# A change to a kernel

A Trainium2 kernel in raw Bass. Each change is traced through the code before it is run; then its result is given, and at the end why.

## The inputs

The reference program's inputs, by name, type and shape:

~~~text
x: float32 [12500, 256]
src: int32 [200000]
dst: int32 [200000]
L0_gnn_W_pre: float32 [256, 256]
L0_gnn_b_pre: float32 [256]
L0_gnn_W1: float32 [256, 256]
L0_gnn_b1: float32 [256]
L0_gnn_W2: float32 [256, 256]
L0_gnn_b2: float32 [256]
L0_gnn_W_post: float32 [256, 256]
L0_gnn_b_post: float32 [256]
L1_gnn_weight: float32 [256, 256]
L1_gnn_attn_l: float32 [4, 64]
L1_gnn_attn_r: float32 [4, 64]
~~~

## The kernel

This version passes the check below. Parts that the changes do not touch are left out, as marked.

~~~python
import concourse.bass as bass
from concourse import mybir
from contextlib import ExitStack
F32 = mybir.dt.float32
BF16 = mybir.dt.bfloat16
I32 = mybir.dt.int32
ALU = mybir.AluOpType
ACT = mybir.ActivationFunctionType
# ... lines 9 to 15 stand in the diff
GPI = 2 * HALF
# ... lines 17 to 22 stand in the diff
EPS = 1e-5
SLOPE = 0.01
def ceil(a, b):
    return -(-a // b)
def build_gnn(nc, x, src, dst, W_pre, b_pre, W1, b1, W2, b2, W_post, b_post, weight, attn_l,
              attn_r, out):
    N, D = x.shape
    E = src.shape[0]
    HEADS, DH = attn_l.shape
    KH = D // P
    TILES = ceil(N, P)
    LAST = N - (TILES - 1) * P
    NP = TILES * P
    ITERS = ceil(E, CPI * P)
    CHUNKS = ITERS * CPI
    GROUPS = ITERS * GPI
# ... lines 39 to 41 left out
    RAW = ceil(CHUNKS, P)
    XW = D + HEADS
    BATCHES = TILES // FB
# ... lines 45 to 52 stand in the diff
    drows = nc.dram_tensor("drows", (TILES, P), F32).ap()
    dst_row = dst.rearrange("(a e) -> a e", a=1)
    with ExitStack() as ctx:
        def sb(name, shape, dt=F32):
            return ctx.enter_context(nc.sbuf_tensor(name, shape, dt))
        def sem(name):
            return ctx.enter_context(nc.semaphore(name))
        acc = sb("acc", [P, KH, NP])
# ... lines 61 to 77 stand in the diff
        hbase_i = sb("hbase_i", [1, HALVES], I32)
        stage = sb("stage", [P, 1], I32)
# ... lines 80 to 83 left out
        bc_bc = sb("bc_bc", [P, D])
        bp_bc = sb("bp_bc", [P, D])
        b1c = sb("b1c", [P, KH])
        b2c = sb("b2c", [P, KH])
# ... lines 88 to 95 stand in the diff
        tmp = xin1[:, 0:D].rearrange("p (k n) -> p k n", k=KH)
        z = xin1[:, D:2 * D].rearrange("p (k n) -> p k n", k=KH)
# ... lines 98 to 100 left out
        rs = sb("rs", [P, 2, 4, FB])
        drs = accf[:, 0:3 * TILES].rearrange("p (a t) -> p a t", a=3)
# ... lines 103 to 116 stand in the diff
        sr = sb("sr", [P, 3, FB])
        RW = RAW * P
# ... lines 119 to 123 left out
        CB = CHUNKS + 2 * CPI
        relb = accf[:, 5 * RW:5 * RW + CB // 2].bitcast(BF16)
        iotaw = accf[:, 5 * RW + CB // 2:5 * RW + CB // 2 + DWIN * CPH]
        assert 5 * RW + CB // 2 + DWIN * CPH <= NP
        wtmp = Gf[:, 0:2 * KH * D]
        wpT = wtmp[:, 0:KH * D].rearrange("p (k d) -> p k d", k=KH)
        w1s = wtmp[:, KH * D:].rearrange("p (k d) -> p k d", k=KH)
        misc = Gf[:, 2 * KH * D:]
# ... lines 132 to 134 left out
        prod = misc[:, 4 * D + 8:4 * D + 8 + KH * 2 * D].rearrange("p (k a d) -> p k a d", k=KH, a=2)
        chk = misc[:, 8 * D + 8:8 * D + 8 + 2 * CHUNKS].rearrange("p (a c) -> p a c", a=2)
# ... lines 137 to 143 stand in the diff
        pA = [ctx.enter_context(nc.psum_tensor(f"pA{i}", [P, 512], F32)) for i in range(2)]
        pT = [ctx.enter_context(nc.psum_tensor(f"pT{i}", [P, 512], F32)) for i in range(2)]
        pX = ctx.enter_context(nc.psum_tensor("pX", [P, 512], F32))
        picked = (pA[0], pA[1], pX, pD)
# ... lines 148 to 150 left out
        s_const = sem("s_const")
# ... lines 152 to 165 left out
        d_sel = [sem(f"d_sel{s}") for s in range(RING)]
# ... lines 167 to 184 left out
        p_h = sem("p_h")
        p_hT = sem("p_hT")
# ... lines 187 to 192 stand in the diff
        p_w = [sem("p_w0"), sem("p_w1")]
        p_dve = sem("p_dve")
        g_in = [sem(f"g_in{s}") for s in range(SLOTS)]
        g_sel = [sem(f"g_sel{s}") for s in range(RING)]
        g_agg = sem("g_agg")
        g_add = sem("g_add")
        c_dbc = sem("c_dbc")
# ... lines 200 to 205 stand in the diff
        c1_w = sem("c1_w")
        c2_x = sem("c2_x")
# ... lines 208 to 220 left out
        w_T = sem("w_T")
# ... lines 222 to 243 left out
        LEFT = FULL + (REST > 0) - (ITERS - 2) * CPI
        def gathered(c, u, s):
            last = (ITERS // 2 - 1) * CPG + min(max(LEFT - s * CPG, 0), CPG)
            if isinstance(u, int) and u == ITERS // 2 - 1:
                return 16 * (c + 1) * last
            return u * (16 * CPG) + (c * last + CPG) * 16
        def cols(t):
            return bass.ds(t * P, P)
# ... lines 252 to 263 left out
        def _(sp):
# ... lines 265 to 279 left out
            sp.dma_start(bp_bc[:, :], b_post.rearrange("(a d) -> a d", a=1).to_broadcast([P, D])).then_inc(s_wload, 16)
            for a, w in enumerate((attn_r, attn_l)):
                sp.dma_start(attn[:, a, :], w.rearrange("(a h) d -> a (h d)", a=1).to_broadcast([P, D])).then_inc(s_wload, 16)
            with nc.allow_non_contiguous_dma(reason="three bias columns of 256 values"):
                for o, i in ((b1c[:, :], b1), (b2c[:, :], b2), (bpre_c, b_pre)):
                    sp.dma_start(o, i.rearrange("(k p) -> p k", p=P)).then_inc(s_bload, 16)
            def load_batch(n, b, tiles):
                sp.dma_start(xin[:, b, 0:tiles, :],
                             x[bass.ds(n * (FB * P), tiles * P), :].rearrange("(t p) d -> p t d", p=P))\
                  .then_inc(p_x[b], 16)
            def store_batch(n, b):
                sp.dma_start(tab1[bass.ds(n * (FB * P), FB * P), :].rearrange("(t p) d -> p t d", p=P),
                             tab[:, b, :, :]).then_inc(p_w[b], 16)
# ... lines 293 to 295 left out
            sp.dma_start(dscr.rearrange("t p -> (t p)").unsqueeze(0), deg[0:1, :]).then_inc(s_dout, 16)
            sp.wait_ge(s_dout, 16)
            sp.dma_start(degr, dscr).then_inc(s_din, 16)
            def sequence(i, loads):
                for b in range(2):
# ... lines 301 to 303 left out
                    sp.wait_ge(p_tab, i * (2 * FB) + FB * (b + 1))
# ... lines 305 to 314 left out
            def load_dinv(t):
                sp.dma_start(dbc[:, :], drows[bass.ds(t, 1), :].to_broadcast([P, P])).then_inc(c_dbc, 16)
            load_dinv(0)
            with sp.Fori(0, TILES - 1) as t:
# ... lines 319 to 329 stand in the diff
                sp.dma_start(xtab[cols(t), :], xo[:, 0:XW]).then_inc(c2_w, 16)
                sp.dma_start(ltab[cols(t), :], xo[:, XW:XW + HEADS]).then_inc(c2_w, 16)
            with sp.Fori(0, TILES - 2) as t:
# ... lines 333 to 335 left out
                sp.dma_start(xin[:, 0, 0, :], x[cols(t + 1), :]).then_inc(c2_x, 16)
# ... lines 337 to 344 left out
            def store_out(b, q, tiles):
                sp.dma_start(out[bass.ds(b * FB * P, tiles * P), :].rearrange("(t p) d -> p t d", p=P),
# ... lines 347 to 350 left out
            def load_windows(b, q):
                _, at = nc.values_load_multi_w_load_instructions(
                    tbase_i[0:1, bass.ds(b * FB, FB)], engines=[mybir.EngineType.SP], min_val=0,
                    max_val=TOP,
                    skip_runtime_bounds_check_because="bases are node numbers, held where windows fit")
                for f in range(FB):
                    sp.dma_start(win[:, q, f, :], xtab[bass.ds(at[f], WIN), :]).then_inc(f_win[q], 16)
# ... lines 358 to 385 left out
        def _(pool):
            pool.memset(ones[:, :], 1.0)
            pool.memset(ones_b[:, :], 1.0)
            pool.memset(ident[:, :], 0.0).then_inc(s_const, 1)
            pool.iota(iota[:, :], [[1, P]], base=0, channel_multiplier=0,
                      allow_small_or_imprecise_dtypes=True).then_inc(s_const, 1)
            pool.wait_ge(s_const, 2)
            pool.affine_select(out=ident[:, :], in_=ident[:, :], compare_op=ALU.not_equal, fill=1.0,
                               base=0, pattern=[[-1, P]], channel_multiplier=1).then_inc(s_const, 1)
            pool.iota(gchk[:, 1, :].rearrange("p (i g) -> p i g", g=GPI), [[P, ITERS], [0, GPI]],
                      base=(1 - LAG) * P, channel_multiplier=0,
                      allow_small_or_imprecise_dtypes=True).then_inc(s_gate, 1)
            pool.iota(iotaw, [[1, DWIN], [0, CPH]], base=0, channel_multiplier=0,
                      allow_small_or_imprecise_dtypes=True).then_inc(s_iota, 1)
            pool.memset(deg, 1.0).then_inc(s_ones, 1)
            def gather(to, table, index):
                return pool.indirect_dma_start(out=to, out_offset=None, in_=table,
                                               in_offset=bass.IndirectOffsetOnAxis(ap=index, axis=0))
# ... lines 404 to 411 left out
                            gather(lg[:, q, t, :], ltab, fst[:, q, 1, t:t + 1]).then_inc(f_in[q], 16)
            pool.wait_ge(s_flag, 1)
# ... lines 414 to 419 stand in the diff
                        pool.wait_ge(c1_w, 16 * TILES + 16)
                    for k in range(GROUPS):
                        s = k % SLOTS
                        if k >= SLOTS:
                            pool.wait_ge(g_agg, c * GROUPS + k - SLOTS + 1)
                        for j in range(CPG):
                            n = k * CPG + j
                            if n < FULL + (REST > 0):
                                gather(G[:, s * CPG + j, :], table, idx[:, n:n + 1]).then_inc(g_in[s], 16)
                attention_rows(True)
            with pool.Else():
                for c, table in enumerate((tab1, tab2)):
                    if c:
                        pool.wait_ge(c1_w, 16 * TILES + 16)
                    with pool.Fori(0, FULL + (REST > 0)) as k:
                        hold(pool, "pool", w_idx, k + (c * (FULL + (REST > 0)) + 1))
                        gather(G[:, 0, :], table, stage[:, 0:1]).then_inc(w_in, 16)
                attention_rows(False)
        @block.scalar
        def _(act):
            def relu_ln(o, i, b, m):
                return act.activation(o, i, ACT.Relu, bias=nrm[:, b, 1, m:m + 1], scale=nrm[:, b, 0, m:m + 1])
# ... lines 442 to 444 left out
            root(0, FB, p_var, p_sd, 1)
            act.wait_ge(s_degc, 1)
# ... lines 447 to 453 stand in the diff
                        if m % FB == 0:
                            act.wait_ge(p_ln, i * 2 + m // FB + 1)
                        relu_ln(h[:, m % 2, :], xin[:, m // FB, m % FB, :], m // FB, m % FB).then_inc(p_h, 1)
                    if 1 <= m <= 2 * FB:
# ... lines 458 to 470 stand in the diff
            with act.Fori(1, BATCHES // 2 - 1) as i:
# ... lines 472 to 476 left out
            act.sem_inc(c1_w, 16)
# ... lines 478 to 486 left out
            def tile_rest(c, t):
                T = t + c * TILES
# ... lines 489 to 496 stand in the diff
                else:
                    root(0, 1, c2_var, c2_sd, t + 1)
                    act.wait_ge(c2_ln, t + 1)
                    relu_ln(h[:, 0, :].rearrange("p (k n) -> p k n", k=KH), acc[:, :, cols(t)], 0, 0)\
                        .then_inc(c2_h, 1)
                    act.wait_ge(c2_hT, t + 1)
                    act.copy(hT[:, 0, :, :].rearrange("p k n -> p (k n)"), pT[0][:, 0:D]).then_inc(c2_hTc, 1)
                    act.wait_ge(c2_w, t * 32 + 32)
                    act.wait_ge(c2_px, t + 1)
                    act.copy(xo[:, :], pX[:, 0:D + 2 * HEADS]).then_inc(c2_xo, 1)
            def put_f(b, q):
                act.copy(fst[:, q, 0, :], fdst[:, bass.ds(b * FB, FB)])
                act.copy(fst[:, q, 1, :], idx[:, bass.ds(b * FB, FB)]).then_inc(f_idx[q], 1)
# ... lines 510 to 512 left out
            def selT_copies(b, q):
                for part in range(2):
                    n = (CPG, FB - CPG)[part] * P
                    act.wait_ge(f_T, b * 2 + part + 1)
                    act.copy(selT[q][part][:, 0:n], agg[part][0:WIN, 0:n]).then_inc(f_Tc, 1)
            def rows(j, q, first, last):
                b = 2 * j + q
                if not (last and q):
                    selT_copies(b + 1, 1 - q)
                if not first:
                    act.wait_ge(f_ob, b - 1)
                for f in range(FB):
                    act.wait_ge(f_rows, b * FB + f + 1)
                    act.copy(xg[:, q, f, :], picked[f % 4][:, 0:XW]).then_inc(f_x, 1)
                    if f == 2 and not (first and q == 0):
                        exps(b - 1)
                        if not (last and q):
# ... lines 530 to 554 left out
            with act.If(bad == 0):
                for c in range(2):
                    with act.Fori(0, TILES - LAG) as t:
# ... lines 558 to 565 left out
            with act.Else():
                for c in range(2):
                    C = FULL + (REST > 0)
                    act.copy(stage[:, 0:1], idx[:, 0:1]).then_inc(w_idx, 1)
                    with act.Fori(1, C) as k:
                        act.wait_ge(w_done, k + c * C)
                        act.copy(stage[:, 0:1], idx[:, bass.ds(k, 1)]).then_inc(w_idx, 1)
# ... lines 573 to 577 left out
        def _(pe):
            def transposes(to, of, last):
# ... lines 580 to 585 stand in the diff
                    ins = pe.matmul(to[:, 0:n], lhsT(k), w[:, k, :], start=(k == 0), stop=(k == KH - 1))
                ins.then_inc(last, 1)
            pe.wait_ge(s_const, 3)
            pe.wait_ge(s_rawf, 2)
            n = 0
            for f in (rawf_s, rawf_d):
                for k in range(0, RAW, 4):
# ... lines 593 to 595 left out
                    for m in range(w):
                        ins = pe.transpose(agg[n % 2][:, m * P:(m + 1) * P],
                                           f[:, (k + m) * P:(k + m + 1) * P], ident[:, :])
                    ins.then_inc(s_rawT, 1)
                    n += 1
            pe.wait_ge(s_rawc, n)
            pe.matmul(pX[:, 0:GROUPS], ones[0:1, :], dstT[0:1, 0:CHUNKS:CPG], start=True, stop=True)\
# ... lines 603 to 606 left out
            for k in range(KH):
                for m in range(KH):
                    ins = pe.transpose(pT[k][:, m * P:(m + 1) * P], wpre[:, m, k * P:(k + 1) * P], ident[:, :])
            ins.then_inc(s_wT, 1)
            pe.wait_ge(s_wTc, 1)
            pe.wait_ge(s_bload, 48)
            for m in range(KH):
                for k in range(KH):
                    ins = pe.matmul(pA[m][:, 0:D], wpT[:, k, m * P:(m + 1) * P], w1s[:, k, :],
                                    start=(k == 0), stop=(k == KH - 1))
            for k in range(KH):
                ins = pe.matmul(pD[:, 0:D], bpre_c[:, k:k + 1].to_broadcast([P, P]), w1s[:, k, :],
                                start=(k == 0), stop=(k == KH - 1))
            ins.then_inc(s_wc, 1)
            pe.wait_ge(s_flag, 1)
            bad = pe.value_load(flag_i[0:1, 0:1], min_val=0, max_val=1)
            with pe.If(bad == 0):
                with pe.Fori(0, HALVES // DEG) as u:
                    for n in range(DEG):
                        q = n % RING
                        pe.wait_ge(d_sel[q], u * (DEG // RING) + (n // RING + 1))
                        pe.wait_ge(d_add, u * DEG + (n + 1))
                        for j in range(CPH):
                            ins = pe.matmul(agg[q % 2][0:1, 0:DWIN], ones_b[:, 0:1], selb[:, q, :, j],
                                            start=(j == 0), stop=(j == CPH - 1))
                        ins.then_inc(d_agg, 1)
            pe.wait_ge(s_din, 16)
            pe.transpose(pX[:, 0:TILES], degr, ident[0:TILES, 0:TILES]).then_inc(s_degT, 1)
            pe.wait_ge(s_dinv, 1)
# ... lines 636 to 642 stand in the diff
                    if 1 <= m <= 2 * FB:
# ... lines 644 to 653 stand in the diff
            pe.wait_ge(p_acc, TILES)
            def project(c, t):
                pe.wait_ge(c_z, t + (c * TILES + 2))
                dense(pA[0], lambda k: z[:, k, :], (Wp if c else W2s)[:, :, :], c_a)
# ... lines 658 to 664 stand in the diff
            def attention(c, t):
                if c:
                    pe.wait_ge(c2_hTc, t + 1)
                    dense(pX, lambda k: hT[:, 0, k, :], Wx[:, :, :], c2_px)
            def consume(c, t):
                for step in (project, turn, attention):
                    step(c, t)
            def group(c, i, r, g, u):
                s = 2 * r + g // HALF
                if g % HALF == 0:
                    pe.wait_ge(g_sel[s], u + staged(c, s))
                pe.wait_ge(g_in[r * GPI + g], gathered(c, u, r * GPI + g))
# ... lines 677 to 686 stand in the diff
                for part in range(2):
# ... lines 688 to 695 stand in the diff
                if not (last and q):
                    transpose_sel(b + 1, j + q, 1 - q)
                pe.wait_ge(f_Tc, b * 2 + 2)
                pe.wait_ge(f_win[q], j * (16 * FB) + 16 * FB)
                for f in range(FB):
                    before = f - 2 if f < 3 else f - 3
                    pe.wait_ge(f_x, b * FB + (before + 4))
                    pe.matmul(picked[f % 4][:, 0:XW], selT[q][f // CPG][:, (f % CPG) * P:(f % CPG + 1) * P],
# ... lines 704 to 710 stand in the diff
                                order[g](c, i - LAG)
                            if g < GPI:
                                group(c, i, r, g, u)
                    iterations(pe, iteration, True)
                    for step, t in ((project, 2), (turn, 2), (project, 1), (attention, 2), (turn, 1), (attention, 1)):
                        step(c, TILES - t)
# ... lines 717 to 724 left out
            with pe.Else():
                for c in range(2):
# ... lines 727 to 733 stand in the diff
        def _(dve):
            class Chain:
                def __init__(self, sem, at=0):
                    self.sem, self.at = sem, at
                def __call__(self, ins, more=0, apart=False):
                    self.at += 1
                    ins.then_inc(self.sem, 1)
# ... lines 741 to 743 left out
                        dve.wait_ge(self.sem, self.at + more)
            link = Chain(s_dve)
# ... lines 746 to 751 stand in the diff
            n = 0
            for which in range(2):
                for k in range(0, RAW, 4):
                    w = min(min(4, RAW - k) * P, CHUNKS - k * P)
                    dve.wait_ge(s_rawT, n + 1)
                    to = dstT if which else idx
                    dve.tensor_copy(to[:, k * P:k * P + w], agg[n % 2][:, 0:w]).then_inc(s_rawc, 1)
# ... lines 759 to 762 left out
            link(dve.tensor_scalar(base_bc[:, :], pX[:, 0:GROUPS], float(TOP), None, ALU.min))
            link(dve.tensor_copy(base_i[0:1, :], base_bc[0:1, :]))
            relv = rel[:, 0:CHUNKS].rearrange("p (g j) -> p g j", j=CPG)
            link(dve.tensor_tensor(relv, dstT[:, 0:CHUNKS].rearrange("p (g j) -> p g j", j=CPG),
                                   base_bc[:, :].unsqueeze(2).to_broadcast([P, GROUPS, CPG]), ALU.subtract))
            relv = relb[:, 0:CHUNKS].rearrange("p (g j) -> p g j", j=CPH)
            link(dve.tensor_tensor(relv, dstT[:, 0:CHUNKS].rearrange("p (g j) -> p g j", j=CPH),
                                   base_bc[:, 0:GROUPS:HALF].unsqueeze(2).to_broadcast([P, HALVES, CPH]),
                                   ALU.subtract))
            link(dve.tensor_copy(hbase_i[0:1, :], base_bc[0:1, 0:GROUPS:HALF]))
            link(dve.tensor_copy(tbase_i[0:1, :].rearrange("p (g j) -> p g j", j=CPG),
                                 base_bc[0:1, 0:ceil(TILES, CPG)].unsqueeze(2).to_broadcast([1, ceil(TILES, CPG), CPG])))
            for a, (r, last) in enumerate(((rel, WIN - 1), (relb, DWIN - 1))):
                link(dve.scalar_tensor_tensor(out=chk[:, a, :], in0=r[:, 0:CHUNKS], scalar=float(last),
                                              in1=r[:, 0:CHUNKS], op0=ALU.subtract, op1=ALU.mult))
            link(dve.tensor_tensor(chk[:, 0, :], chk[:, 0, :], chk[:, 1, :], ALU.max))
            if CHUNKS > FULL + (REST > 0):
                link(dve.memset(chk[:, 0, FULL + (REST > 0):], 0.0))
            if REST:
                assert REST % 32 == 0
# ... lines 783 to 787 left out
            link(dve.tensor_reduce(fsum[:, 1:2], gchk[:, 0, 0:ceil(E, CPG * P)], axis=AX.X, op=ALU.add))
            dve.tensor_tensor(fsum[:, 4:5], fsum[:, 0:1], fsum[:, 1:2], ALU.add).then_inc(s_viol, 1)
            dve.wait_ge(s_vsum, 1)
            dve.tensor_scalar(flag_i[0:1, 0:1], pX[0:1, 0:1], 0.0, None, ALU.is_gt).then_inc(s_flag, 1)
            for r in (rel, relb):
# ... lines 793 to 798 left out
            for k in range(KH):
                ins = dve.tensor_copy(wpT[:, k, :], pT[k][:, 0:D])
            ins.then_inc(s_wTc, 1)
            dve.wait_ge(s_flag, 1)
            bad = dve.value_load(flag_i[0:1, 0:1], min_val=0, max_val=1)
            def polish(to, r, v, t, step):
                step(dve.tensor_tensor(t, r, r, ALU.mult))
                step(dve.tensor_tensor(t, t, v, ALU.mult))
                step(dve.tensor_scalar(t, t, -0.5, 1.5, ALU.mult, ALU.add))
                step(dve.tensor_tensor(to, r, t, ALU.mult))
            def variance(b, n, var):
                dve.tensor_scalar(rs[:, b, 0, 0:n], mv[:, b, 0:n, 1], EPS, None, ALU.add).then_inc(var, 1)
            def rstd(b, n, sd, at, link, last):
# ... lines 812 to 814 left out
                dve.scalar_tensor_tensor(out=nrm[:, b, 1, 0:n], in0=mv[:, b, 0:n, 0], scalar=-1.0,
                                         in1=nrm[:, b, 0, 0:n], op0=ALU.mult, op1=ALU.mult).then_inc(last, 1)
            def moments(b, tiles, of, chain, more):
                for m in tiles:
                    for k in range(KH):
                        ins = dve.bn_stats(stats[:, m, k, :], of(m, k))
                chain(ins, more, apart=True)
                for m in tiles:
                    ins = dve.bn_aggr(mv[:, b, m, :], stats[:, m, :, :])
                return ins
            def of_batch(b):
                return lambda m, k: xin[:, b, m, k * P:(k + 1) * P]
            PAIRS = [range(m, min(m + 2, FB)) for m in range(0, FB, 2)]
            dve.wait_ge(p_x[0], 16)
            chain = Chain(p_dve)
            for pair in PAIRS:
                ins = moments(0, pair, of_batch(0), chain, 0)
            chain(ins)
            variance(0, FB, p_var)
            rstd(0, FB, p_sd, 1, chain, p_ln)
            assert chain.at == 10
            dve.wait_ge(s_wc, 1)
            for m in range(KH):
                dve.tensor_copy(Wc[:, m, :], pA[m][:, 0:D])
            dve.tensor_copy(bc_bc[:, :], pD[:, 0:D])
            for k in range(KH):
                for a in range(2):
                    ins = dve.tensor_tensor(prod[:, k, a, :], Wx[:, k, 0:D], attn[:, a, :], ALU.mult)
            link(ins)
            for k in range(KH):
                for a in range(2):
                    o = D + a * HEADS
                    ins = dve.tensor_reduce(Wx[:, k, o:o + HEADS],
                                            prod[:, k, a, :].rearrange("p (h d) -> p h d", h=HEADS),
                                            axis=AX.X, op=ALU.add)
            ins.then_inc(s_wcc, 1)
# ... lines 851 to 860 stand in the diff
                    max_val=TOP,
                    skip_runtime_bounds_check_because="bases are node numbers, held where windows fit")
                return values
            with dve.If(bad == 0):
                def select_b(k, q):
                    dve.tensor_tensor(selb[:, q, :, :],
                                      relb[:, bass.ds(k * CPH, CPH)].unsqueeze(1).to_broadcast([P, DWIN, CPH]),
                                      iotab[:, :, :], ALU.is_equal).then_inc(d_sel[q], 1)
                for q in range(RING):
                    select_b(q, q)
                dve.sem_inc(d_add, 2)
                with dve.Fori(0, HALVES // DEG) as u:
                    for n in range(DEG):
                        q = n % RING
                        if q == 0:
                            at = windows(u * DEG + n, RING, hbase_i)
                        dve.wait_ge(d_agg, u * DEG + (n + 1))
                        dve.wait_ge(d_add, u * DEG + (n + 2))
                        dve.tensor_tensor(acc[0:1, 1, bass.ds(at[q], DWIN)], acc[0:1, 1, bass.ds(at[q], DWIN)],
                                          agg[q % 2][0:1, 0:DWIN], ALU.add).then_inc(d_add, 1)
                        select_b(u * DEG + (n + RING), q)
                dve.wait_ge(d_add, HALVES + 2)
            with dve.Else():
                with dve.Fori(0, E) as e:
                    n = dve.value_load(dst_row[0:1, bass.ds(e, 1)], min_val=0, max_val=N - 1)
                    dve.tensor_scalar(acc[0:1, 1, bass.ds(n, 1)], acc[0:1, 1, bass.ds(n, 1)], 1.0, None, ALU.add)\
# ... lines 887 to 892 left out
            link(dve.reciprocal(drs[:, 1, :], drs[:, 1, :]))
            polish(dinv[:, :], drs[:, 1, :], drs[:, 0, :], drs[:, 2, :], link)
# ... lines 895 to 911 stand in the diff
                    for b, at in ((1, 0), (0, 9)):
                        if b == 0 and last:
                            continue
                        if m == at:
                            dve.wait_ge(p_x[b], 16 * i + (16 if b else 32) + (16 if b and last else 0))
                        if at <= m < at + len(PAIRS):
                            ins = moments(b, PAIRS[m - at], of_batch(b), chain, more)
                            if m == at + len(PAIRS) - 1:
                                chain(ins, more)
# ... lines 921 to 923 left out
                assert chain.at == (10 if last else 20)
# ... lines 925 to 928 left out
            def scaled(c, t):
                T = t + c * TILES
                dve.wait_ge(c_dbc, T * 16 + 16)
# ... lines 932 to 940 stand in the diff
                    chain(dve.tensor_tensor(tsb[:, 0, :], xin[:, 0, 0, :], bp_bc[:, :], ALU.add), more)
                    dve.wait_ge(c_a, T + 1)
                    chain(dve.tensor_tensor(acc[:, :, cols(t)],
                                            pA[0][:, 0:D].rearrange("p (k n) -> p k n", k=KH),
                                            tsb[:, 0, :].rearrange("p (k n) -> p k n", k=KH), ALU.add), more)
                    dve.sem_inc(c2_x1, 1)
                    chain(moments(0, range(1), lambda m, k: acc[:, k, cols(t)], chain, more), more)
                    variance(0, 1, c2_var)
# ... lines 949 to 957 stand in the diff
                more = j * 16
                for q in range(2):
# ... lines 960 to 965 left out
                    chain(dve.tensor_tensor(sm[:, 0, :, :], xg[:, q, :, D:XW], lg[:, q, :, :], ALU.add), more)
                    chain(dve.scalar_tensor_tensor(out=sm[:, 1, :, :], in0=sm[:, 0, :, :], scalar=SLOPE,
                                                   in1=sm[:, 0, :, :], op0=ALU.mult, op1=ALU.max), more)
                    chain(dve.tensor_reduce(sr[:, 0, :], sm[:, 1, :, :], axis=AX.X, op=ALU.max), more)
                    dve.tensor_tensor(sm[:, 2, :, :], sm[:, 1, :, :],
                                      sr[:, 0, :].unsqueeze(2).to_broadcast([P, FB, HEADS]), ALU.subtract)\
                       .then_inc(f_sh, 1)
                    if fast and not last:
# ... lines 974 to 976 left out
                    chain(dve.tensor_reduce(sr[:, 1, :], sm[:, 3, :, :], axis=AX.X, op=ALU.add), more)
                    chain(dve.reciprocal(sr[:, 2, :], sr[:, 1, :]), more)
                    chain(dve.tensor_tensor(sm[:, 4, :, :], sm[:, 3, :, :],
                                            sr[:, 2, :].unsqueeze(2).to_broadcast([P, FB, HEADS]), ALU.mult), more)
                    chain(dve.tensor_tensor(wt.rearrange("p f (h d) -> p f h d", h=HEADS),
                                            xg[:, q, :, 0:D].rearrange("p f (h d) -> p f h d", h=HEADS),
                                            sm[:, 4, :, :].unsqueeze(3).to_broadcast([P, FB, HEADS, DH]), ALU.mult), more)
                    chain(dve.tensor_reduce(att[:, :, :], wt[:, :, :].rearrange("p f (h d) -> p f d h", h=HEADS),
                                            axis=AX.X, op=ALU.add), more)
                    if not first:
                        dve.wait_ge(f_out[q], 16 * j)
                    for k in range(KH):
                        ins = dve.tensor_tensor(
                            ob[:, q, :, k * P:(k + 1) * P].rearrange("p f (r d) -> p f r d", d=DH),
                            acc[:, k, bass.ds(b * (FB * P), FB * P)].rearrange("p (f r d) -> p f r d", f=FB, d=DH),
                            att[:, :, :].unsqueeze(2).to_broadcast([P, FB, P // DH, DH]), ALU.add)
                    ins.then_inc(f_ob, 1)
                assert chain.at == 16
            with dve.If(bad == 0):
                dve.sem_inc(g_add, 2)
                for c in range(2):
                    if c:
                        dve.wait_ge(c1_acc, TILES)
                    for q in range(2):
                        select(sel, 0, q, q, g_sel[q])
                    def iteration(i, r, consuming, u=0):
                        if consuming:
                            dve.wait_ge(g_add, i * GPI + (c * GROUPS + 2))
                            scaled(c, i - LAG)
                        at = windows(i * GPI, GPI)
                        for g in range(GPI):
                            if g % HALF == 0:
# ... lines 1009 to 1014 stand in the diff
                            dve.wait_ge(g_add, n + 2)
                            dve.tensor_tensor(acc[:, :, bass.ds(at[g], WIN)], acc[:, :, bass.ds(at[g], WIN)],
                                              agg[g % 2][:, 0:KH * WIN].rearrange("p (k n) -> p k n", k=KH),
# ... lines 1018 to 1026 stand in the diff
                select_f(2, 0)
                attend(0, True, True)
# ... lines 1029 to 1031 left out
            with dve.Else():
                C = FULL + (REST > 0)
                for c in range(2):
                    if c:
                        dve.wait_ge(c1_acc, TILES)
                    def edges(k, n):
                        dve.wait_ge(w_T, k + (c * C + 1))
                        dve.tensor_copy(tmp[:, :, :], pT[0][:, 0:D].rearrange("p (k n) -> p k n", k=KH))\
                           .then_inc(w_c, 1)
                        hold(dve, "dve", w_c, k + (c * C + 1))
                        with dve.Fori(0, n) as j:
                            d = dve.value_load(dst_row[0:1, bass.ds(k * P + j, 1)], min_val=0, max_val=N - 1)
                            dve.tensor_tensor(acc[:, :, bass.ds(d, 1)], acc[:, :, bass.ds(d, 1)],
                                              tmp[:, :, bass.ds(j, 1)], ALU.add).then_inc(w_add, 1)
# ... lines 1046 to 1048 left out
                        edges(k, P)
                    if REST:
# ... lines 1051 to 1056 stand in the diff
                    attend(j, False, False)
_INS = ["x", "src", "dst", "L0_gnn_W_pre", "L0_gnn_b_pre", "L0_gnn_W1", "L0_gnn_b1", "L0_gnn_W2",
        "L0_gnn_b2", "L0_gnn_W_post", "L0_gnn_b_post", "L1_gnn_weight", "L1_gnn_attn_l",
        "L1_gnn_attn_r"]
def kernel(**inputs):
# ... lines 1062 to 1067 left out
    for name in _INS:
        a = _np.ascontiguousarray(inputs[name])
        arrays[f"in_{name}_dram"] = a
        args.append(nc.dram_tensor(f"in_{name}_dram", a.shape, _mybir.dt.from_np(a.dtype), kind="ExternalInput").ap())
    args.append(nc.dram_tensor("out_0_dram", inputs["x"].shape, F32, kind="ExternalOutput").ap())
# ... lines 1073 to 1075 left out
~~~

## The check

Each version is built for the chip and then run in the instruction-level simulator with its race detector on. The run must end, and the outputs must be finite and agree with the reference within bounds. A version can fail by a data race, a semaphore race, a deadlock, NaN or inf, wrong values, a read of memory that it has not written, or a refusal by the build. The simulator fills memory that was never written with NaN and refuses most reads of bytes that still belong to an earlier tile.

## Change 1, to the kernel above

~~~diff
--- before.py
+++ after.py
@@ -9,7 +9,7 @@
 AX = mybir.AxisListType
 P = 128
 CPG = 4
-WIN = 80
+WIN = 48
 DWIN = 80
 DEG = 28
 HALF = 2
@@ -17,6 +17,7 @@
 CPH = CPG * HALF
 CPI = 2 * CPH
 RING = 4
+PIECES = 3
 SLOTS = 2 * GPI
 LAG = 2
 FB = 7
@@ -45,8 +46,9 @@
     TOP = NP - max(WIN, DWIN)
     assert TILES % (2 * FB) == 0 and ITERS == TILES and KH == 2 and HEADS * DH == D
     assert HALVES % DEG == 0 and DEG % RING == 0 and RAW * P >= CHUNKS and GROUPS <= 512 and ITERS % 2 == 0 and LAG == 2
-    tab1 = nc.dram_tensor("tab1", (NP, D), F32).ap()
-    tab2 = nc.dram_tensor("tab2", (NP, D), F32).ap()
+    PW = PIECES * D
+    tab1 = nc.dram_tensor("tab1", (NP, PW), BF16).ap()
+    tab2 = nc.dram_tensor("tab2", (NP, PW), BF16).ap()
     xtab = nc.dram_tensor("xtab", (NP, XW), F32).ap()
     ltab = nc.dram_tensor("ltab", (NP, HEADS), F32).ap()
     dscr = nc.dram_tensor("dscr", (TILES, P), F32).ap()
@@ -61,17 +63,22 @@
         accf = acc[:, :, :].rearrange("p h n -> p (h n)")
         idx = sb("idx", [P, CHUNKS + CPI], I32)
         fdst = sb("fdst", [P, TILES], I32)
-        rel = sb("rel", [P, CHUNKS + CPI])
+        rel = sb("rel", [P, CHUNKS + CPI], BF16)
         base_i = sb("base_i", [1, GROUPS], I32)
         base_bc = sb("base_bc", [P, GROUPS])
         iota = sb("iota", [P, P])
         ident = sb("ident", [P, P])
+        ident_b = sb("ident_b", [P, P], BF16)
         ones = sb("ones", [P, P])
         ones_b = sb("ones_b", [P, P], BF16)
         dinv = sb("dinv", [P, TILES])
-        G = sb("G", [P, RING * CPH, D])
-        sel = sb("sel", [P, RING * CPH, WIN])
-        selb = sel[:, :, :].rearrange("p j w -> p (j w)")[:, 0:RING * CPH * DWIN // 2].bitcast(BF16)\
+        G = sb("G", [P, RING * CPH, PW], BF16)
+        GF = RING * CPH * PW // 2
+        Gf = G[:, :, :].rearrange("p j d -> p (j d)").bitcast(F32)
+        sel = sb("sel", [P, RING, WIN, CPH], BF16)
+        self_ = sel[:, :, :, :].rearrange("p s w j -> p (s w j)")[:, 0:2 * FB * WIN]\
+            .rearrange("p (f w) -> p f w", w=WIN)
+        selb = Gf[:, GF - RING * CPH * DWIN // 2:GF].bitcast(BF16)\
             .rearrange("p (s w j) -> p s w j", s=RING, j=CPH)
         iotab = sb("iotab", [P, DWIN, CPH], BF16)
         tbase_i = sb("tbase_i", [1, ceil(TILES, CPG) * CPG], I32)
@@ -88,8 +95,9 @@
         xin = sb("xin", [P, 2, FB, D])
         h = sb("h", [P, 2, D])
         hT = sb("hT", [P, 2, KH, P])
-        tsb = sb("tsb", [P, 2, D])
-        tab = sb("tab", [P, 2, FB, D])
+        tsb = sb("tsb", [P, 4, D])
+        tab = Gf[:, 0:2 * FB * PW // 2].bitcast(BF16).rearrange("p (b f d) -> p b f d", b=2, f=FB)
+        tabs = sb("tabs", [P, PW], BF16)
         drow = sb("drow", [P, P])
         dbc = sb("dbc", [P, P])
         xin1 = xin[:, 1, :, :].rearrange("p t d -> p (t d)")
@@ -103,14 +111,13 @@
         degr = accf[0:TILES, 4 * TILES:4 * TILES + P]
         nrm = sb("nrm", [P, 2, 2, FB])
         flag_i = sb("flag_i", [1, 1], I32)
-        Gf = G[:, :, :].rearrange("p j d -> p (j d)")
         xg = Gf[:, 0:2 * FB * XW].rearrange("p (q f w) -> p q f w", q=2, f=FB)
         win = Gf[0:WIN, 2 * FB * XW:4 * FB * XW].rearrange("p (q f w) -> p q f w", q=2, f=FB)
-        assert 2 * WIN >= DWIN and 4 * FB * XW <= RING * CPH * D and CPG <= FB <= 2 * CPG and 2 * FB <= RING * CPH
+        wt = Gf[:, 4 * FB * XW:4 * FB * XW + FB * D].rearrange("p (f d) -> p f d", f=FB)
+        att = Gf[:, 4 * FB * XW + FB * D:4 * FB * XW + FB * (D + DH)].rearrange("p (f d) -> p f d", f=FB)
+        assert 4 * FB * XW + FB * (D + DH) <= GF and CPG <= FB <= 2 * CPG and 2 * FB <= RING * CPH
         ob = xin
         selT = [[a[0:WIN, :, :].rearrange("p k d -> p (k d)") for a in pair] for pair in ((W2s, Wp), (Wc, Wx))]
-        wt = tab[:, 0, :, :]
-        att = tab[:, 1, :, 0:DH]
         lg = sb("lg", [P, 2, FB, HEADS])
         fst = sb("fst", [P, 2, 2, FB], I32)
         sm = sb("sm", [P, 6, FB, HEADS])
@@ -137,7 +144,7 @@
         gchk = misc[:, 8 * D + 8 + 2 * CHUNKS:8 * D + 8 + 2 * CHUNKS + 2 * GROUPS]\
             .rearrange("p (a c) -> p a c", a=2)
         fsum = misc[:, 8 * D + 8 + 2 * CHUNKS + 2 * GROUPS:8 * D + 16 + 2 * CHUNKS + 2 * GROUPS]
-        assert 2 * KH * D + 8 * D + 16 + 2 * CHUNKS + 2 * GROUPS <= RING * CPH * D
+        assert 2 * KH * D + 8 * D + 16 + 2 * CHUNKS + 2 * GROUPS <= GF - RING * CPH * DWIN // 2
         deg = acc[0:1, 1, :]
         agg = [ctx.enter_context(nc.psum_tensor(f"agg{i}", [P, 512], F32)) for i in range(2)]
         pD = ctx.enter_context(nc.psum_tensor("pD", [P, 512], F32))
@@ -187,6 +194,9 @@
         p_hTc = sem("p_hTc")
         p_a = sem("p_a")
         p_t = sem("p_t")
+        p_hi = sem("p_hi")
+        p_rest = sem("p_rest")
+        p_mid = sem("p_mid")
         p_tab = sem("p_tab")
         p_tT = sem("p_tT")
         p_acc = sem("p_acc")
@@ -200,6 +210,9 @@
         c_tmp = sem("c_tmp")
         c_z = sem("c_z")
         c_a = sem("c_a")
+        c1_hi = sem("c1_hi")
+        c1_rest = sem("c1_rest")
+        c1_mid = sem("c1_mid")
         c1_tab = sem("c1_tab")
         c1_tT = sem("c1_tT")
         c1_acc = sem("c1_acc")
@@ -319,11 +332,11 @@
                 sp.wait_ge(c_tmp, t + 1)
                 load_dinv(t + 1)
                 sp.wait_ge(c1_tab, t + 1)
-                sp.dma_start(tab2[cols(t), :], tab[:, 0, 0, :]).then_inc(c1_w, 16)
+                sp.dma_start(tab2[cols(t), :], tabs[:, :]).then_inc(c1_w, 16)
             sp.wait_ge(c_tmp, TILES)
             load_dinv(0)
             sp.wait_ge(c1_tab, TILES)
-            sp.dma_start(tab2[cols(TILES - 1), :], tab[:, 0, 0, :]).then_inc(c1_w, 16)
+            sp.dma_start(tab2[cols(TILES - 1), :], tabs[:, :]).then_inc(c1_w, 16)
             sp.dma_start(xin[:, 0, 0, :], x[0:P, :]).then_inc(c2_x, 16)
             def store_x(t):
                 sp.wait_ge(c2_xo, t + 1)
@@ -414,6 +427,7 @@
             bad = pool.value_load(flag_i[0:1, 0:1], min_val=0, max_val=1)
             for q in range(2):
                 pool.wait_ge(p_w[q], 16 * (BATCHES // 2))
+            pool.wait_ge(p_tT, TILES)
             with pool.If(bad == 0):
                 for c, table in enumerate((tab1, tab2)):
                     if c:
@@ -447,7 +461,7 @@
             act.activation(drs[:, 1, :], drs[:, 0, :], ACT.Sqrt).then_inc(s_droot, 1)
             def sequence(i, first, last):
                 done = i * (2 * FB)
-                for m in range(2 * FB + 2):
+                for m in range(2 * FB + 3):
                     if m == 5:
                         root(1, FB, p_var, p_sd, i * 2 + 2)
                     if m < 2 * FB:
@@ -458,13 +472,17 @@
                         act.wait_ge(p_hT, done + m)
                         act.copy(hT[:, (m - 1) % 2, :, :].rearrange("p k n -> p (k n)"),
                                  pT[(m - 1) % 2][:, 0:D]).then_inc(p_hTc, 1)
-                    if m >= 2:
+                    if 2 <= m <= 2 * FB + 1:
                         n = m - 2
                         if n % FB == 0 and not first:
                             act.wait_ge(p_w[n // FB], 16 * i)
                         act.wait_ge(p_t, done + n + 1)
-                        act.activation(tab[:, n // FB, n % FB, :], tsb[:, n % 2, :], ACT.Copy,
-                                       scale=dinv[:, bass.ds(i * (2 * FB) + n, 1)]).then_inc(p_tab, 1)
+                        act.activation(tab[:, n // FB, n % FB, 0:D], tsb[:, n % 4, :], ACT.Copy,
+                                       scale=dinv[:, bass.ds(i * (2 * FB) + n, 1)]).then_inc(p_hi, 1)
+                    if m >= 3:
+                        n = m - 3
+                        act.wait_ge(p_rest, done + n + 1)
+                        act.copy(tab[:, n // FB, n % FB, D:2 * D], tsb[:, n % 4, :]).then_inc(p_mid, 1)
                     if m == 2 * FB - 1 and not last:
                         root(0, FB, p_var, p_sd, i * 2 + 3)
             sequence(0, True, False)
@@ -489,8 +507,10 @@
                 if c == 0:
                     act.wait_ge(c1_w, t * 16 + 16)
                     act.wait_ge(c_a, T + 1)
-                    act.activation(tab[:, 0, 0, :], pA[0][:, 0:D], ACT.Copy,
-                                   scale=dinv[:, bass.ds(t, 1)]).then_inc(c1_tab, 1)
+                    act.activation(tabs[:, 0:D], pA[0][:, 0:D], ACT.Copy,
+                                   scale=dinv[:, bass.ds(t, 1)]).then_inc(c1_hi, 1)
+                    act.wait_ge(c1_rest, t + 1)
+                    act.copy(tabs[:, D:2 * D], tsb[:, 0, :]).then_inc(c1_mid, 1)
                     act.wait_ge(c1_tT, t + 1)
                     act.copy(acc[:, :, cols(t)], pT[0][:, 0:D].rearrange("p (k n) -> p k n", k=KH))\
                        .then_inc(c1_acc, 1)
@@ -580,6 +600,12 @@
                 for k in range(KH):
                     ins = pe.transpose(to[:, k * P:(k + 1) * P], of(k), ident[:, :])
                 ins.then_inc(last, 1)
+            def unsplit(to, of, last):
+                for k in range(KH):
+                    for p in range(PIECES):
+                        ins = pe.matmul(to[:, k * P:(k + 1) * P], of(p * D + k * P), ident_b[:, :],
+                                        start=(p == 0), stop=(p == PIECES - 1))
+                ins.then_inc(last, 1)
             def dense(to, lhsT, w, last):
                 n = w.shape[-1]
                 for k in range(KH):
@@ -636,7 +662,7 @@
             pe.transpose(pX[0:TILES, 0:P], dinv[:, :], ident[:, :]).then_inc(s_dinvT, 1)
             def sequence(i):
                 done = i * (2 * FB)
-                for m in range(2 * FB + 2):
+                for m in range(2 * FB + 4):
                     if m < 2 * FB:
                         pe.wait_ge(p_h, done + m + 1)
                         transposes(pT[m % 2], lambda k: h[:, m % 2, k * P:(k + 1) * P], p_hT)
@@ -644,10 +670,10 @@
                         q = (m - 1) % 2
                         pe.wait_ge(p_hTc, done + m)
                         dense(pA[q], lambda k: hT[:, q, k, :], Wc[:, :, :], p_a)
-                    if m >= 2:
-                        n = m - 2
+                    if m >= 4:
+                        n = m - 4
                         pe.wait_ge(p_tab, done + n + 1)
-                        transposes(agg[n % 2], lambda k: tab[:, n // FB, n % FB, k * P:(k + 1) * P], p_tT)
+                        unsplit(agg[n % 2], lambda o: tab[:, n // FB, n % FB, o:o + P], p_tT)
             pe.wait_ge(s_wcc, 1)
             with pe.Fori(0, BATCHES // 2) as i:
                 sequence(i)
@@ -658,7 +684,7 @@
             def turn(c, t):
                 if c == 0:
                     pe.wait_ge(c1_tab, t + 1)
-                    transposes(pT[0], lambda k: tab[:, 0, 0, k * P:(k + 1) * P], c1_tT)
+                    unsplit(pT[0], lambda o: tabs[:, o:o + P], c1_tT)
                 else:
                     pe.wait_ge(c2_h, t + 1)
                     transposes(pT[0], lambda k: h[:, 0, k * P:(k + 1) * P], c2_hT)
@@ -677,10 +703,12 @@
                 pe.wait_ge(g_add, i * GPI + (c * GROUPS + g + 1))
                 first = 2 * r * CPH + g * CPG
                 for k in range(KH):
-                    for j in range(first, first + CPG):
-                        ins = pe.matmul(agg[g % 2][:, k * WIN:(k + 1) * WIN],
-                                        G[:, j, k * P:(k + 1) * P], sel[:, j, :],
-                                        start=(j == first), stop=(j == first + CPG - 1))
+                    for j in range(CPG):
+                        for p in range(PIECES):
+                            o = p * D + k * P
+                            ins = pe.matmul(agg[g % 2][:, k * WIN:(k + 1) * WIN], G[:, first + j, o:o + P],
+                                            sel[:, s, :, g % HALF * CPG + j],
+                                            start=(j + p == 0), stop=(j == CPG - 1 and p == PIECES - 1))
                 ins.then_inc(g_agg, 1)
             def transpose_sel(b, k, q, first=False):
                 hold(pe, "pe", f_sel[q], k + 1)
@@ -688,8 +716,8 @@
                     if not first:
                         hold(pe, "pe", f_Tc, b * 2 - 1 + part)
                     for f in range(part * CPG, (CPG, FB)[part]):
-                        ins = pe.transpose(agg[part][0:WIN, (f - part * CPG) * P:(f - part * CPG + 1) * P],
-                                           sel[:, q * FB + f, :], ident[:, :])
+                        ins = pe.matmul(agg[part][0:WIN, (f - part * CPG) * P:(f - part * CPG + 1) * P],
+                                        self_[:, q * FB + f, :], ident_b[:, :], start=True, stop=True)
                     ins.then_inc(f_T, 1)
             def pick(j, q, last):
                 b = 2 * j + q
@@ -704,7 +732,7 @@
                               win[:, q, f, :], start=True, stop=True).then_inc(f_rows, 1)
             with pe.If(bad == 0):
                 for c in range(2):
-                    order = ({1: project, 2: turn}, {1: project, 3: turn, 4: attention})[c]
+                    order = ({1: project, 3: turn}, {1: project, 3: turn, 4: attention})[c]
                     def iteration(i, r, consuming, u=0):
                         for g in range(GPI + 1):
                             if consuming and g in order:
@@ -727,7 +755,7 @@
                     C = FULL + (REST > 0)
                     with pe.Fori(0, C) as k:
                         pe.wait_ge(w_in, k * 16 + (c * C + 1) * 16)
-                        transposes(pT[0], lambda m: G[:, 0, m * P:(m + 1) * P], w_T)
+                        unsplit(pT[0], lambda o: G[:, 0, o:o + P], w_T)
                     with pe.Fori(0, TILES) as t:
                         consume(c, t)
         @block.vector
@@ -746,6 +774,8 @@
             dve.memset(raw_s, 0)
             dve.memset(raw_d, 0).then_inc(s_pad, 1)
             dve.memset(idx[:, CHUNKS:], 0)
+            dve.wait_ge(s_const, 3)
+            dve.tensor_copy(ident_b[:, :], ident[:, :])
             dve.wait_ge(s_edges, 32 * (1 + (FULL % P > 0) + (REST > 0)))
             dve.tensor_copy(rawf_s, raw_s).then_inc(s_rawf, 1)
             dve.tensor_copy(rawf_d, raw_d).then_inc(s_rawf, 1)
@@ -851,10 +881,9 @@
             dve.wait_ge(s_wcc, 1)
             dve.wait_ge(s_ones, 1)
             def select(to, i, s, q, last):
-                dve.tensor_tensor(to[:, s * CPH:(s + 1) * CPH, :],
-                                  rel[:, bass.ds(i * CPI + q * CPH, CPH)].unsqueeze(2).to_broadcast([P, CPH, WIN]),
-                                  iota[:, 0:WIN].unsqueeze(1).to_broadcast([P, CPH, WIN]),
-                                  ALU.is_equal).then_inc(last, 1)
+                dve.tensor_tensor(to[:, s, :, :],
+                                  rel[:, bass.ds(i * CPI + q * CPH, CPH)].unsqueeze(1).to_broadcast([P, WIN, CPH]),
+                                  iotab[:, 0:WIN, :], ALU.is_equal).then_inc(last, 1)
             def windows(g, n, bases=base_i):
                 _, values = nc.values_load_multi_w_load_instructions(
                     bases[0:1, bass.ds(g, n)], engines=[mybir.EngineType.DVE], min_val=0,
@@ -895,17 +924,29 @@
             dve.sem_inc(s_dinv, 1)
             dve.wait_ge(s_dinvT, 1)
             dve.tensor_copy(drow[0:TILES, :], pX[0:TILES, 0:P]).then_inc(s_drow, 1)
+            def rest(to, of, t, hi, last):
+                dve.scalar_tensor_tensor(out=to, in0=of, scalar=dinv[:, bass.ds(t, 1)], in1=hi,
+                                         op0=ALU.mult, op1=ALU.subtract).then_inc(last, 1)
             def sequence(i, last):
                 done = i * (2 * FB)
                 chain = Chain(p_dve)
                 more = i * 20 + 10
-                for m in range(2 * FB + 2):
+                for m in range(2 * FB + 4):
                     if 1 <= m <= 2 * FB:
                         q = (m - 1) % 2
                         dve.wait_ge(p_a, done + m)
-                        dve.tensor_tensor(tsb[:, q, :], pA[q][:, 0:D], bc_bc[:, :], ALU.add).then_inc(p_t, 1)
-                    if m >= 2:
+                        dve.tensor_tensor(tsb[:, (m - 1) % 4, :], pA[q][:, 0:D], bc_bc[:, :], ALU.add).then_inc(p_t, 1)
+                    if 2 <= m <= 2 * FB + 1:
                         n = m - 2
+                        dve.wait_ge(p_hi, done + n + 1)
+                        rest(tsb[:, n % 4, :], tsb[:, n % 4, :], done + n, tab[:, n // FB, n % FB, 0:D], p_rest)
+                    if 3 <= m <= 2 * FB + 2:
+                        n = m - 3
+                        dve.wait_ge(p_mid, done + n + 1)
+                        dve.tensor_tensor(tab[:, n // FB, n % FB, 2 * D:PW], tsb[:, n % 4, :],
+                                          tab[:, n // FB, n % FB, D:2 * D], ALU.subtract).then_inc(p_tab, 1)
+                    if m >= 4:
+                        n = m - 4
                         dve.wait_ge(p_tT, done + n + 1)
                         dve.tensor_copy(acc[:, :, cols(done + n)],
                                         agg[n % 2][:, 0:D].rearrange("p (k n) -> p k n", k=KH)).then_inc(p_acc, 1)
@@ -932,9 +973,17 @@
                 dve.wait_ge(c_z, T + 1)
                 dve.tensor_tensor(tmp[:, :, :], acc[:, :, cols(t)],
                                   dbc[:, :].unsqueeze(1).to_broadcast([P, KH, P]), ALU.mult).then_inc(c_tmp, 1)
+            def split(c, t):
+                if c == 0:
+                    dve.wait_ge(c1_hi, t + 1)
+                    rest(tsb[:, 0, :], pA[0][:, 0:D], t, tabs[:, 0:D], c1_rest)
             def residual(c, t):
                 T = t + c * TILES
-                if c:
+                if c == 0:
+                    dve.wait_ge(c1_mid, t + 1)
+                    dve.tensor_tensor(tabs[:, 2 * D:PW], tsb[:, 0, :], tabs[:, D:2 * D], ALU.subtract)\
+                       .then_inc(c1_tab, 1)
+                else:
                     chain = Chain(c2_dve)
                     more = t * 9
                     dve.wait_ge(c2_x, 16 * t + 16)
@@ -949,9 +998,9 @@
                     rstd(0, 1, c2_sd, t + 1, lambda x: chain(x, more), c2_ln)
                     assert chain.at == 9
             def select_f(b, q):
-                dve.tensor_tensor(sel[:, q * FB:(q + 1) * FB, :],
+                dve.tensor_tensor(self_[:, q * FB:(q + 1) * FB, :],
                                   rel[:, bass.ds(b * FB, FB)].unsqueeze(2).to_broadcast([P, FB, WIN]),
-                                  iota[:, 0:WIN].unsqueeze(1).to_broadcast([P, FB, WIN]),
+                                  iotab[:, 0:WIN, 0].unsqueeze(1).to_broadcast([P, FB, WIN]),
                                   ALU.is_equal).then_inc(f_sel[q], 1)
             def attend(j, first, fast, last=False):
                 chain = Chain(f_dve)
@@ -1009,6 +1058,8 @@
                                 s = 2 * (1 - r) + g // HALF
                                 select(sel, i + 1, s, g // HALF, g_sel[s])
                             if consuming and g == 1:
+                                split(c, i - LAG)
+                            if consuming and g == 2 - c:
                                 residual(c, i - LAG)
                             n = i * GPI + (c * GROUPS + g)
                             dve.wait_ge(g_agg, n + 1)
@@ -1018,9 +1069,11 @@
                                               ALU.add).then_inc(g_add, 1)
                     iterations(dve, iteration)
                     dve.wait_ge(g_add, (c + 1) * GROUPS + 2)
-                    for step in (scaled, residual):
-                        for t in (TILES - 2, TILES - 1):
-                            step(c, t)
+                    for t in (TILES - 2, TILES - 1):
+                        scaled(c, t)
+                    for t in (TILES - 2, TILES - 1):
+                        split(c, t)
+                        residual(c, t)
                 for q in range(2):
                     select_f(q, q)
                 dve.wait_ge(f_T, 2)
@@ -1051,6 +1104,7 @@
                         edges(FULL, REST)
                     with dve.Fori(0, TILES) as t:
                         scaled(c, t)
+                        split(c, t)
                         residual(c, t)
                 attend(0, True, False)
                 with dve.Fori(1, BATCHES // 2) as j:
~~~

### Trace

1. Hunks in order.
 - WIN goes from 80 to 48, PIECES is new. tab1/tab2 become BF16 [NP, 3D].
 - rel becomes BF16, and ident_b is new. G becomes BF16 [P, 32, PW] with f32 view Gf. sel becomes BF16 [P, 4, WIN, 8] with view self_, and selb moves into the tail of Gf.
 - tsb has 4 buffers, tab moves into Gf, tabs is new, wt and att move into Gf.
 - New semaphores: p_hi, p_rest, p_mid, c1_hi, c1_rest, c1_mid.
 - SP stores tabs. Pool also waits p_tT.
 - ACT writes the high and middle pieces. PE gets `unsplit`, lag 4, split group matmuls, and `turn` at g=3 for c=0.
 - DVE gets ident_b, a new `select`, `rest`, `split`, a changed `residual` and a new tail.

2. Sizes, with D=256 (KH=2). PW=768 and GF=32*384=12288 floats. tab takes 14*384=5376 floats from 0. selb takes 1280 floats, 11008 to 12288. The setup area has 1024+2048+16+2*CHUNKS+2*GROUPS floats. The old assert held it to 8192, below 11008, so it misses selb. xg and win take 28*XW, and wt and att follow; for HEADS and DH of ordinary size the sum is under 12288. G grows 16384 bytes while the old tab frees 14336 and sel frees 7168. tsb, tabs and ident_b add 3840, and rel shrinks. The total falls, so space closes. self_ needs 672 of 1536 elements.

3. Does tab overwrite setup data still being read? ACT writes tab only after `act.wait_ge(p_t, done + n + 1)`. DVE increments p_t in `sequence`, after its waits on s_wc and its own prod and attn reads. PE's reads of wpT, w1s and bpre_c precede s_wc. selb's readers are finished by d_agg/d_add before `sequence`. Closed.

4. Does a gather overwrite tab or selb early? Pool waits for both p_w sums, and now `pool.wait_ge(p_tT, TILES)`. PE therefore has read every tab tile. p_tT follows p_tab, which follows DVE's degree phase. Closed by that added wait.

5. Phase 1, buffer tsb. Tile 0 is written at DVE m=1, cut in place at m=2 after p_hi 1, and read by ACT for the middle piece at ACT step 3 after p_rest 1. DVE reads it for the low piece at m=3 after p_mid 1. Tile 4 reuses tsb[0] at DVE m=5, after p_a 5. By then ACT's read is finished through p_mid. PE's step 5 dense also follows PE step 4, which waited p_tab 1. Last trips: tile 13 gets its low piece at m=16 and its acc copy at m=17, both inside range(18). ACT ends at m=16 with mid 13, inside range(17). Counts per trip are 14 on every per-tile semaphore.

6. Phase 1, pA. PE now lags four, so does dense(tile 2) at step 3 overwrite pA[0] before DVE has read tile 0? PE waits p_hTc 3. ACT makes that at step 3, after its step 2 wait for p_t 1, the increment of DVE's read. A middle trip, m=8: p_hTc 8 follows ACT step 7's wait for p_t 6, which is tile 5, the earlier user of pA[1]. Closed.

7. Phase 1, agg. unsplit of tile n waits p_tab n+1, made at DVE step n+3. The copy of tile n-2 sits at DVE step n+2, so it is earlier in the FIFO. pT, h and hT keep their pairs: ACT still waits p_hT before reusing h, and PE waits p_h before pT. The next trip's write into tab[0,0] follows p_hT of that trip, so PE has left the earlier unsplits, and p_w covers the store.

8. Deadlock in phase 1? DVE step m waits p_hi m-1, p_mid m-2 and p_tT m-3. ACT step m needs p_t m-1 and p_rest m-2, both from DVE step m-1, and p_hT m from PE step m-1. PE step m needs p_tab m-3 from DVE step m-1. root(1) at ACT step 5 needs the earlier moments. DVE previously needed PE step m, itself behind ACT step m, so no tighter loop appears. The SP p_tab 7 comes at DVE m=9, ahead of that step's p_x[0] wait.

9. Second phase, c=0. PE projects at g=1; ACT waits c_a and writes tabs[0:D], c1_hi. DVE at g=1 waits c1_hi and reads pA[0], so the two bank readers are ordered. ACT waits c1_rest and writes the middle piece. DVE at `g == 2 - c` = 2 waits c1_mid and increments c1_tab; PE turns at g=3. PE group 2 needs only add 0 and group 3 add 1, both before these waits can bite. project(t+1) follows turn(t), whose c1_tab t+1 implies both readers of pA[0] finished. tabs is rewritten only after c1_w (t*16+16) and c1_tT t. Closed.

10. Tail of c=0. DVE does scaled(T-2), scaled(T-1), split and residual of T-2, then of T-1. SP needs c_tmp T-1 and c1_tab T-2 for the last dbc load; both are in by then. PE does project, turn, project, turn, and matches. With c=1, `g == 2 - c` is 1, as before, and split is empty. The fallback loop runs scaled, split, residual against project, turn and fits too. ACT's unseen z lines are not judged.

11. Indices. The group reads `sel[:, s, :, g % HALF * CPG + j]`. For g=3, r=1: s=3, columns 4 to 7, G chunks 28 to 31, the same as rel columns 12 to 15. G slots k%8 times 4 agree. Starts occur once per k, after the previous column group is closed, so clearing the bank's bits loses nothing (the Trainium skill's PSUM page clears bits, not data). Matmul pairs are BF16 with BF16 and output fp32.

12. Values. BF16 rel is exact for 0 to 47, and larger offsets stay outside after rounding, so the flag still trips. TOP stays NP-80 while WIN is 48: a last group past TOP+47 raises the flag and takes the fallback, which is slower but correct. Three pieces carry about 24 bits. wt and att are first written by DVE after all g_agg, so no G reader remains. ident_b is written after s_const 3, and PE reads it behind p_tab.

13. Operands. scalar_tensor_tensor takes one PSUM input, one SBUF input and an fp32 [P,1] scalar, which the Trainium skill's PSUM page allows (at most one tensor input from PSUM). No fault was found. The riskiest new access is PE's overwriting of pA under lag four, closed by ACT's p_t wait before p_hTc. The forecast is a pass, with left-out lines and a possible slow fallback as the residue.

Verdict before the run: it passes the check (chance of passing: 82 in 100).

### Result

The version passed the check. It also gave the right result on a Trainium2 chip.

## Why change 1 passed

A near version failed with a data race:

~~~text
RaceCondition: Single-core race (core 0)
WRITE(G) without proper synchronization with prior op READ(G) which is PE instruction #2577, but this WRITE is only synchronized with PE instructions through #2576. The current op is SDMA packets on SWDGE queue 0 (qPoolDynamic) engines 0,1,2,3,4,5,6,7,8,9,10,11,12,13,14,15 (#12 on engine 0).
Prior Instruction I-12440 :  PE Matmult wait:S[p_tab]>=R[PE_tmp_12392] out=[dt.float32@agg0_set:[[512, 128], [1, 128]]] in=[dt.bfloat16@ident_b_set:[[128, 128], [1, 128]], dt.bfloat16@G_set+9216:[[24576, 128], [1, 128]]] start_tensor_calc=True stop_tensor_calc=False tile_size=(128, 128) tile_position=(0, 0) 
[cut]
~~~

From that version to this one:

~~~diff
--- before.py
+++ after.py
@@ -428,4 +428,5 @@
             for q in range(2):
                 pool.wait_ge(p_w[q], 16 * (BATCHES // 2))
+            pool.wait_ge(p_tT, TILES)
             with pool.If(bad == 0):
                 for c, table in enumerate((tab1, tab2)):
~~~

`tab` used to be its own buffer; here it is cut from `Gf`, the float view of `G`. Its 14 tiles fill G chunks 0 to 13, and Pool's gathers write those chunks. The store waits `pool.wait_ge(p_w[q], 16 * (BATCHES // 2))` cover SP's DMA reads of `tab`. PE also reads it, in `unsplit(agg[n % 2], lambda o: tab[:, n // FB, n % FB, o:o + P], p_tT)`. Stores and unsplits both start from `p_tab`, and neither waits for the other. Finished stores order PE only as far as DVE's own `p_tT` waits before the last `p_tab`: in the last trip those reach tile 11, so the unsplits of tiles 12 and 13 stay open.

The added `pool.wait_ge(p_tT, TILES)` closes this. Each `unsplit` increments `p_tT` on its last matmul, and matmuls complete in program order (the Trainium skill's TensorE page), so the full count means that every PE read of `tab` is over. It stands before `pool.If(bad == 0)`, so it guards both branches.

The near version differs only by this line. Its message names a `WRITE(G)` by packets on `qPoolDynamic` against a PE read at `G_set+9216`, waiting on `p_tab`. Counted in bf16 elements, 9216 = 12 * 768, the start of tile 12. It says that the write was ordered only through PE #2576, while the read is #2577. The missing order comes from the code; the message confirms it.

The trace in hindsight. The forecast was right. Step 4 decided it: it named the gathers over `tab`, saw that the `p_w` sums needed `p_tT` beside them, and quoted the new wait. The near run bears that out.

Step 9 is false in "both before these waits can bite": only add 0 precedes them. Add 1 follows `split(c, i - LAG)` in DVE's g=1 pass. It still closes, since of PE's work in that pass `split` needs only `project`, which stands before PE's group 1.

Step 13 picked the reuse of `pA` as the riskiest access; the near run shows that the gathers over the last tiles of `tab` had only the one wait. The pass settles the doubts about space, operands and deadlock for the input that was run. Step 10 left ACT's z lines unjudged, and step 12's fallback for a last group is not shown by a run.

To carry over. When a staging buffer is moved into memory that later gathers fill, list every engine that reads it, and check that the gathering queue's waits cover each reader's last read, directly or through another engine's waits, not only the reads of the DMA stores.
